# A change to a kernel

A Trainium2 kernel in raw Bass. Each change is traced through the code before it is run; then its result is given, and at the end why.

## The inputs

The reference program's inputs, by name, type and shape:

~~~text
x: float32 [64, 128, 256]
ctx_1024: float32 [64, 128, 256]
L0_attn_in_proj_w: float32 [1288, 256]
L0_attn_conv_w: float32 [768, 1, 4]
L0_attn_conv_b: float32 [768]
L0_attn_norm_w: float32 [512]
L0_attn_out_proj_w: float32 [256, 512]
L0_attn_dt_bias: float32 [8]
L0_attn_A_log: float32 [8]
L0_attn_D_param: float32 [8]
L0_xattn_Wq: float32 [256, 256]
L0_xattn_bq: float32 [256]
L0_xattn_Wk: float32 [256, 256]
L0_xattn_bk: float32 [256]
L0_xattn_Wv: float32 [256, 256]
L0_xattn_bv: float32 [256]
L0_xattn_Wo: float32 [256, 256]
L0_xattn_bo: float32 [256]
L0_ffn_wf: float32 [256, 256]
L0_ffn_uf: float32 [256, 256]
L0_ffn_bf: float32 [256]
L0_ffn_wi: float32 [256, 256]
L0_ffn_ui: float32 [256, 256]
L0_ffn_bi: float32 [256]
L0_ffn_wc: float32 [256, 256]
L0_ffn_uc: float32 [256, 256]
L0_ffn_bc: float32 [256]
L0_ffn_wo: float32 [256, 256]
L0_ffn_uo: float32 [256, 256]
L0_ffn_bo: float32 [256]
L0_ffn_in_c: float32 [256]
L1_attn_w_q: float32 [256, 256]
L1_attn_w_k: float32 [256, 64]
L1_attn_w_v: float32 [256, 64]
L1_attn_w_o: float32 [256, 256]
L1_attn_g: float32 [256]
L1_xattn_Wq: float32 [256, 256]
L1_xattn_bq: float32 [256]
L1_xattn_Wk: float32 [256, 256]
L1_xattn_bk: float32 [256]
L1_xattn_Wv: float32 [256, 256]
L1_xattn_bv: float32 [256]
L1_ffn_gate_w: float32 [8, 256]
L1_ffn_lb_bias: float32 [8]
L1_ffn_expert_gate_w: float32 [8, 128, 256]
L1_ffn_expert_up_w: float32 [8, 128, 256]
L1_ffn_expert_down_w: float32 [8, 256, 128]
L1_ffn_shared_gate_w: float32 [256, 256]
L1_ffn_shared_up_w: float32 [256, 256]
L1_ffn_shared_down_w: float32 [256, 256]
~~~

## The kernel

This version passes the check below. Parts that the changes do not touch are left out, as marked.

~~~python
from contextlib import ExitStack, contextmanager
import numpy as np
import concourse.bass as bass
from concourse import mybir
P = 128
D = 256
DI = 512
NH = 8
HD = 64
CONV = 4
XBC = DI + 2 * P
HEADS = 16
# ... lines 13 to 46 left out
SIGNALS = {
# ... lines 48 to 54 left out
    "layer0": """
# ... lines 56 to 58 left out
        m_cur m_xn m_tr m_xnT m_xbc m_raw m_tap m_conv2 m_conv m_z m_ztanh m_zg m_xtanh m_xbcs
        m_xtr m_g m_xt m_xdt m_xd m_gm m_cum m_rel m_exp m_M m_y m_yx m_y2 m_ss m_seed m_rs
# ... lines 61 to 87 left out
def decoder(nc, args, xo_dram, cum_dram, table, out):
# ... lines 89 to 95 left out
    with ExitStack() as stack:
        def sb(name, shape, dt=F32):
            return stack.enter_context(nc.sbuf_tensor(name, shape, dt))
        S = {name: stack.enter_context(nc.semaphore(name))
             for name in ["const_loaded"] + [f"x_loaded{c}" for c in range(8)]}
# ... lines 101 to 108 left out
        bank = [stack.enter_context(nc.psum_tensor(f"bank{k}", [P, 512], F32)) for k in range(8)]
        def past(count):
            return not isinstance(count, int) or count > 0
# ... lines 112 to 146 left out
        TAB = 3 * NH + 2
        tab = sb("tab", [P, NB * TAB])
        tab3 = tab[:, :].rearrange("p (b n) -> p b n", n=TAB)
        w_dt = sb("w_dt", [P, 2, NH])
# ... lines 151 to 177 left out
        expA = small_cols("expA", NH)
        dtb = small_cols("dtb", NH)
        dpar = small_cols("dpar", NH)
# ... lines 181 to 314 left out
        dt_stage = work[0:NH, 512:512 + D]
        bo2_in = work[:, 768:768 + D]
        CHUNK = max(1, NB // 8)
        with phase("consts") as block:
# ... lines 319 to 328 left out
            def _(e):
# ... lines 330 to 332 left out
                for c in range(2):
                    last = e.transpose(bank[4][:, c * NH:c * NH + NH], dt_stage[:, c * P:c * P + P],
                                       ident[0:NH, 0:NH])
# ... lines 336 to 338 left out
                for k in range(2):
                    last = mm3(e, bank[5][:, 0:D], (bvr[:, 0, k:k + 1].to_broadcast([P, P]),
                                                    bvr[:, 1, k:k + 1].to_broadcast([P, P])),
# ... lines 342 to 344 left out
            def _(e):
                for dst, src in ((cw, conv_w.rearrange("(j p) o k -> p j (o k)", p=P)),
# ... lines 347 to 358 left out
                                 (dt_stage, in_proj[DI + XBC:DI + XBC + NH, :])):
# ... lines 360 to 363 left out
                e.activation(w_dt[:, :, :], bank[4][:, 0:2 * NH].rearrange("p (k n) -> p k n", k=2), ACT.Copy)\
# ... lines 365 to 368 left out
            def _(e):
# ... lines 370 to 379 left out
                e.tensor_copy(d_state[:, :, :], inc.unsqueeze(2).to_broadcast([P, 2, P])).then_inc(S["start_state"], 1)
# ... lines 381 to 388 left out
        mean_all, rstd_all = tab3[:, :, 3 * NH], tab3[:, :, 3 * NH + 1]
# ... lines 390 to 392 left out
        def heads_of(a):
            return a.rearrange("p (b h) -> p b h", h=NH)
        with phase("steps") as block:
            @block.sync
            def _(e):
                e.wait_ge(S["p_kept"], 1)
                e.dma_start(cum_dram.rearrange("(k c) (h t) -> (c h) k t", k=NT // CR, h=NH),
# ... lines 400 to 402 left out
            def _(e):
# ... lines 404 to 429 left out
                def norm(b, k):
                    if past(b - 3): e.wait_ge(S["p_tr"], b - 3)
                    e.tensor_scalar(pxn[k], x_res[:, ds(b * D, D)], tab[:, ds(b * TAB + 3 * NH, 1)],
                                    tab[:, ds(b * TAB + 3 * NH + 1, 1)], ALU.subtract, ALU.mult)\
# ... lines 434 to 441 left out
                link(e.tensor_tensor(heads_of(v), heads_of(dt_bank[:, 0:NT]),
                                     dtb.unsqueeze(1).to_broadcast([P, NB, NH]), ALU.add))
# ... lines 444 to 447 left out
                e.tensor_copy(tab3[:, :, 2 * NH:3 * NH], heads_of(dt))
                link(e.tensor_tensor(heads_of(nd), heads_of(dt), expA.unsqueeze(1).to_broadcast([P, NB, NH]),
                                     ALU.mult))
                e.tensor_copy(tab3[:, :, 0:NH], heads_of(nd)).then_inc(S["p_nd"], 1)
                e.wait_ge(S["p_cum"], 1)
                e.tensor_copy(tab3[:, :, NH:2 * NH], heads_of(cum_bank[:, 0:NT]))
            @block.tensor
            def _(e):
# ... lines 456 to 461 left out
                def dt_of(b, k):
                    e.wait_ge(S["p_xnT"], b + 1)
                    for c in range(2):
                        last = e.matmul(dt_bank[:, ds(b * NH, NH)], pxT[k][:, c * P:c * P + P], w_dt[:, c, :],
# ... lines 466 to 507 left out
        m_xdt_ = wk(DI)
        m_xD = m_xt_
        m_E = wk(NH * P).rearrange("p (h t) -> p h t", t=P)
# ... lines 511 to 515 left out
        c_dec, c_dt = cur[:, NH:2 * NH], cur[:, 2 * NH:3 * NH]
# ... lines 517 to 534 left out
        def head_cols(blk, odd, g):
            return blk * NH + 2 * g + odd
        def attention_stage(pre, qT, kT, vx, kv_of, Pb, PT, rT, sc_banks, pt_bank, o_bank, o_free):
# ... lines 538 to 563 left out
            def inverse(e, b):
# ... lines 565 to 568 left out
                e.tensor_copy(a_wide.rearrange("p (h d) -> p h d", d=DH),
                              a_ri.unsqueeze(2).to_broadcast([P, HEADS, DH])).then_inc(S[pre + "_rinv"], 1)
# ... lines 571 to 619 left out
        with phase("layer0") as block:
            @block.sync
            def _(e):
                def load_sums(b):
                    if past(b): e.wait_ge(S["m_y"], 2 * b)
# ... lines 625 to 647 left out
            def _(e):
# ... lines 649 to 666 left out
                def m_tokens(b):
# ... lines 668 to 670 left out
                    last.then_inc(S["m_xtr"], 1)
                    e.matmul(bank[0][:, 0:P], m_acc[:, 4, :], m_acc[:, 5, :], start=True, stop=True)\
                        .then_inc(S["m_g"], 1)
                def m_mix(b, half):
                    e.wait_ge(S["m_M"], 2 * b + 1 + half)
                    if half == 0:
                        e.wait_ge(S["m_xdt"], b + 1)
                        e.wait_ge(S["m_gm"], b + 1)
                    for h in range(4 * half, 4 * half + 4):
                        last = e.matmul(bank[0][:, h * HD:h * HD + HD], m_E[:, h, :],
                                        m_xdt_[:, h * HD:h * HD + HD], start=True, stop=True)
                    last.then_inc(S["m_y"], 1)
# ... lines 683 to 753 left out
                        r_forget_input(b)
                    b = i - 3
                    if live(b):
                        att0["turn"](e, b, 0)
                        att0["scores"](e, b, 1)
                        att0["turn"](e, b, 1)
                    b = i - 1
                    if live(b):
                        m_tokens(b)
                    b = i - 5
                    if live(b):
                        r_candidate_out(b)
                    b = i - 3
                    if live(b):
                        att0["turn"](e, b, 2)
                    b = i - 1
                    if live(b):
                        m_mix(b, 0)
                        m_mix(b, 1)
                    b = i - 3
                    if live(b):
                        att0["turn"](e, b, 3)
                    b = i - 2
                    if live(b):
                        c_transpose(b)
                    b = i
                    if live(b):
                        m_transpose(b)
                    b = i - 3
                    if live(b):
                        att0["turn_inverse"](e, b)
                    b = i - 1
                    if live(b):
                        m_turn(b)
                    b = i - 2
                    if live(b):
                        c_project(b)
                    b = i - 3
                    if live(b):
                        att0["values"](e, b)
                    b = i
                    if live(b):
                        m_project(b)
                    b = i - 2
                    if live(b):
                        c_turn_qk(b)
                pipeline(e, 5, step)
            @block.scalar
            def _(e):
                def hi(pre, b, dst, src, *free):
                    e.wait_ge(S[pre + "_tr"], b + 1)
                    for user in free:
                        if past(b): e.wait_ge(S[user], b)
                    e.activation(dst, src, ACT.Copy).then_inc(S[pre + "_hi"], 1)
                def take_T(ready, b, dst, src, done, *free):
                    e.wait_ge(S[ready], b + 1)
                    for user in free:
                        if past(b): e.wait_ge(S[user], b)
                    e.activation(dst, src, ACT.Copy).then_inc(S[done], 1)
                def m_taps(b):
                    e.wait_ge(S["m_xbc"], b + 1)
                    if past(b): e.wait_ge(S["m_xbcs"], b)
                    if past(b): e.wait_ge(S["m_ytr"], b)
                    if past(b): e.wait_ge(S["m_ss"], b)
                    e.activation(m_raw_[:, 0:4, :], bank[1][:, :].rearrange("p (j t) -> p j t", t=P), ACT.Copy)
                    e.activation(m_raw_[:, 4:6, :], bank[0][:, 0:2 * P].rearrange("p (j t) -> p j t", t=P), ACT.Copy)\
                        .then_inc(S["m_raw"], 1)
                    e.wait_ge(S["m_raw"], b + 1)
                    if past(b): e.wait_ge(S["m_g"], b)
                    if past(b): e.wait_ge(S["m_xtr"], b)
                    for j in range(6):
                        last = e.activation(m_acc[:, j, :], m_raw_[:, j, :], ACT.Identity,
                                            bias=cb[:, j:j + 1], scale=cw[:, j, CONV - 1:CONV])
                    last.then_inc(S["m_tap"], 1)
                def m_gate(b):
                    e.wait_ge(S["m_z"], b + 1)
                    if past(b): e.wait_ge(S["m_y2"], b)
                    e.activation(m_zg_, bank[2][:, :], ACT.Tanh, scale=0.5).then_inc(S["m_ztanh"], 1)
                def m_silu(b):
                    e.wait_ge(S["m_conv"], b + 1)
# ... lines 834 to 841 stand in the diff
                    e.activation(m_E[:, 4 * half:4 * half + 4, :], m_E[:, 4 * half:4 * half + 4, :], ACT.Exp,
                                 scale=-1.0).then_inc(S["m_exp"], 1)
                def m_square(b):
                    e.wait_ge(S["m_y2"], b + 1)
                    if past(b): e.wait_ge(S["m_rs"], b)
                    e.activation(m_E[:, 0:4, :].rearrange("p h t -> p (h t)"), m_y_, ACT.Square, accum_out=m_ss_)\
                        .then_inc(S["m_ss"], 1)
                def m_yhi(b):
                    e.wait_ge(S["m_ytr"], b + 1)
                    if past(b): e.wait_ge(S["m_out"], b)
                    e.activation(m_yT[:, 0], bank[1][:, :].rearrange("p (k t) -> p k t", t=P), ACT.Copy)\
                        .then_inc(S["m_yhi"], 1)
                def c_values(b):
                    e.wait_ge(S["c_kb"], b + 1)
                    if past(b): e.wait_ge(S["c_pv"], b)
                    e.activation(c_vx.rearrange("p (h d) -> p h d", d=VX)[:, :, 0:DH], bank[5][:, D:2 * D].rearrange("p (h d) -> p h d", d=DH), ACT.Copy)\
                        .then_inc(S["c_v"], 1)
                def c_heads(b):
                    e.wait_ge(S["c_qtr"], b + 1)
                    if past(4 * b): e.wait_ge(S["c_sc"], 4 * b)
                    e.activation(c_kT_, bank[3][:, D:2 * D].rearrange("p (k t) -> p k t", k=2), ACT.Copy)\
                        .then_inc(S["c_kT"], 1)
                    for odd, mask in enumerate(c_masks):
                        e.activation(c_qT[:, odd], bank[3][:, 0:D].rearrange("p (k t) -> p k t", k=2),
                                     ACT.Copy, scale=mask).then_inc(S["c_qT"], 1)
                def c_ohi(b):
                    e.wait_ge(S["c_o"], b + 1)
                    if past(b): e.wait_ge(S["c_proj"], b)
                    e.activation(c_oT[:, 0], c_o_.rearrange("p (k t) -> p k t", k=2), ACT.Copy)\
                        .then_inc(S["c_ohi"], 1)
                def r_gates(b):
                    e.wait_ge(S["r_fi"], b + 1)
                    if past(b): e.wait_ge(S["r_d"], b)
                    for j in range(4):
                        e.activation(r_tfi_[:, j, :], bank[7][:, j * P:j * P + P], ACT.Tanh, scale=0.5,
                                     bias=gb[:, j:j + 1]).then_inc(S["r_tfi"], 1)
                def r_candidate(b):
                    e.wait_ge(S["r_go"], b + 1)
                    for j in range(2):
                        e.activation(r_tg_[:, j, :], bank[7][:, j * P:j * P + P], ACT.Tanh,
                                     bias=gb[:, 4 + j:5 + j]).then_inc(S["r_tg"], 1)
                    if past(16 * b): e.wait_ge(S["r_store"], 16 * b)
                    e.activation(r_xo_[:, :], bank[7][:, D:2 * D], ACT.Copy).then_inc(S["r_xo"], 1)
                def step(i):
                    b = i - 3
                    if live(b):
                        att0["exponents"](e, b, 2)
                        att0["exponents"](e, b, 3)
                        att0["take"](e, b, 2)
                    b = i - 5
                    if live(b):
                        r_candidate(b)
                    b = i - 3
                    if live(b):
                        att0["take"](e, b, 3)
                    b = i - 2
                    if live(b):
                        hi("c", b, c_T[:, 0], bank[3][:, :].rearrange("p (k t) -> p k t", k=4), "c_kv")
                    b = i - 3
                    if live(b):
                        att0["take_inverse"](e, b)
                    b = i - 1
                    if live(b):
                        m_square(b)
                    b = i
                    if live(b):
                        take_T("m_tr", b, m_xT, bank[0][:, 0:D].rearrange("p (k t) -> p k t", k=2), "m_xnT",
                               "m_xbc", "m_z")
                    b = i - 1
                    if live(b):
                        m_yhi(b)
                    b = i - 3
                    if live(b):
                        c_ohi(b)
                    b = i
                    if live(b):
                        m_exp(b, 0)
                    b = i - 2
                    if live(b):
                        c_values(b)
                        c_heads(b)
                    b = i
                    if live(b):
                        m_taps(b)
                    b = i - 4
                    if live(b):
                        take_T("r_tr", b, r_T, bank[7][:, 0:D].rearrange("p (k t) -> p k t", k=2), "r_xnT", "r_go")
                    b = i - 2
                    if live(b):
                        att0["exponents"](e, b, 0)
                    b = i
                    if live(b):
                        m_gate(b)
                        m_exp(b, 1)
                    b = i - 2
                    if live(b):
                        att0["exponents"](e, b, 1)
                    b = i
                    if live(b):
                        m_silu(b)
                    b = i - 2
                    if live(b):
                        att0["take"](e, b, 0)
                    b = i - 4
                    if live(b):
                        r_gates(b)
                    b = i - 2
                    if live(b):
                        att0["take"](e, b, 1)
                    b = i
                    if live(b):
                        m_tokens(b)
                pipeline(e, 5, step)
            @block.vector
            def _(e):
                def lo(pre, b, dst, src, high):
                    e.wait_ge(S[pre + "hi"], b + 1)
                    e.tensor_tensor(dst, src, high.bitcast(F32), ALU.subtract).then_inc(S[pre + "lo"], 1)
                def apply_norm(pre, b, dst, src, mean, rstd):
                    e.tensor_scalar(dst, src, mean, rstd, ALU.subtract, ALU.mult).then_inc(S[pre + "_xn"], 1)
                def m_current(b):
                    if past(b): e.wait_ge(S["m_rel"], 2 * b)
                    if past(b): e.wait_ge(S["m_xdt"], b)
                    e.tensor_scalar(cur, tab[:, ds(b * TAB, TAB)], 1.0, None, ALU.mult).then_inc(S["m_cur"], 1)
                    e.wait_ge(S["m_cur"], b + 1)
                    if past(b): e.wait_ge(S["m_tr"], b)
                    apply_norm("m", b, m_xn_, x_res[:, ds(b * D, D)], cur[:, 3 * NH:3 * NH + 1],
                               cur[:, 3 * NH + 1:3 * NH + 2])
                def m_convolve(b):
                    e.wait_ge(S["m_tap"], b + 1)
                    for k in range(1, CONV):
                        if k > 1:
                            e.wait_ge(S["m_conv2"], 2 * b + k - 1)
                        for j in range(6):
                            last = e.scalar_tensor_tensor(
                                out=m_acc[:, j, k:P], in0=m_raw_[:, j, 0:P - k],
                                scalar=cw[:, j, CONV - 1 - k:CONV - k], in1=m_acc[:, j, k:P],
                                op0=ALU.mult, op1=ALU.add)
                        last.then_inc(S["m_conv2" if k < CONV - 1 else "m_conv"], 1)
                def m_silu(b):
                    e.wait_ge(S["m_xtanh"], b + 1)
                    e.scalar_tensor_tensor(out=m_acc, in0=m_raw_, scalar=1.0, in1=m_acc,
                                           op0=ALU.add, op1=ALU.mult).then_inc(S["m_xbcs"], 1)
                def m_gate(b):
                    e.wait_ge(S["m_ztanh"], b + 1)
                    e.scalar_tensor_tensor(out=m_zg_, in0=m_zg_, scalar=1.0, in1=bank[2][:, :],
                                           op0=ALU.add, op1=ALU.mult).then_inc(S["m_zg"], 1)
                def m_masked(b):
# ... lines 990 to 995 stand in the diff
                    for h in range(4 * half, 4 * half + 4):
                        last = e.tensor_scalar(m_E[:, h, :], m_E[:, h, :], c_dec[:, h:h + 1], 0.0,
                                               ALU.subtract, ALU.max)
                    last.then_inc(S["m_rel"], 1)
                def m_weights(b, half):
                    e.wait_ge(S["m_exp"], 2 * b + 1 + half)
                    part = m_E[:, 4 * half:4 * half + 4, :]
                    if half == 0:
                        e.wait_ge(S["m_gm"], b + 1)
                    e.tensor_tensor(part, part, m_Gm.unsqueeze(1).to_broadcast([P, 4, P]), ALU.mult)\
                        .then_inc(S["m_M"], 1)
                def m_gated(b):
                    e.wait_ge(S["m_y"], 2 * b + 2)
                    e.wait_ge(S["m_xd"], b + 1)
                    e.wait_ge(S["m_zg"], b + 1)
                    if past(b): e.wait_ge(S["m_ytr"], b)
                    e.tensor_tensor(m_y_, bank[0][:, :], m_xD, ALU.add).then_inc(S["m_yx"], 1)
                    e.wait_ge(S["m_yx"], b + 1)
                    e.tensor_tensor(m_y_, m_y_, m_zg_, ALU.mult).then_inc(S["m_y2"], 1)
                def m_root(b):
                    e.wait_ge(S["m_ss"], b + 1)
                    e.tensor_scalar(m_ss_, m_ss_, float(4 * DI * EPS), None, ALU.add).then_inc(S["m_seed"], 1)
                    if past(b): e.wait_ge(S["m_x1"], b)
                    rsqrt_seed(e, "m", b, m_ss_, m_xh_, m_t_, m_r_)
                def m_ylow(b):
                    e.wait_ge(S["m_yhi"], b + 1)
                    e.tensor_tensor(m_yT[:, 1], bank[1][:, :].rearrange("p (k t) -> p k t", t=P),
                                    m_yT[:, 0].bitcast(F32), ALU.subtract).then_inc(S["m_ylo"], 1)
                def m_residual(b):
                    e.wait_ge(S["m_out"], b + 1)
                    e.wait_ge(S["m_rs"], b + 1)
                    e.scalar_tensor_tensor(out=x_res[:, ds(b * D, D)], in0=bank[2][:, 0:D], scalar=m_r_, in1=x_res[:, ds(b * D, D)],
                                           op0=ALU.mult, op1=ALU.add).then_inc(S["m_x1"], 1)
                def c_norm(b):
                    e.wait_ge(S["c_rs"], b + 1)
                    if past(b): e.wait_ge(S["c_tr"], b)
                    apply_norm("c", b, c_xn_, x_res[:, ds(b * D, D)], c_cols[1][:, 0:1], c_cols[5])
                def c_bias(b):
                    e.wait_ge(S["c_kv"], b + 1)
                    e.tensor_tensor(c_qk[:, D:2 * D], bank[5][:, 0:D], bqk_row[:, D:2 * D], ALU.add)\
                        .then_inc(S["c_kb"], 1)
                    e.tensor_tensor(c_qk[:, 0:D], bank[4][:, 0:D], bqk_row[:, 0:D], ALU.add).then_inc(S["c_qb"], 1)
                def c_rotate(b):
                    e.wait_ge(S["c_rot"], b + 1)
                    e.tensor_tensor(c_qk.rearrange("p (h d) -> p h d", d=DH), c_qk.rearrange("p (h d) -> p h d", d=DH),
                                    const[:, C_COS:C_COS + DH].unsqueeze(1).to_broadcast([P, 2 * HEADS, DH]),
                                    ALU.mult).then_inc(S["c_cos"], 1)
                    e.wait_ge(S["c_cos"], b + 1)
                    e.tensor_tensor(c_rot_, c_rot_, c_qk, ALU.add).then_inc(S["c_qr"], 1)
                def c_residual(b):
                    e.wait_ge(S["c_proj"], b + 1)
                    e.wait_ge(S["c_x1b"], b + 1)
                    e.tensor_tensor(x_res[:, ds(b * D, D)], bank[6][:, D:2 * D], x_res[:, ds(b * D, D)], ALU.add).then_inc(S["c_x2"], 1)
                def r_norm(b):
                    e.wait_ge(S["r_rs"], b + 1)
                    if past(b): e.wait_ge(S["r_tr"], b)
                    apply_norm("r", b, r_xn_, x_res[:, ds(b * D, D)], r_cols[1][:, 0:1], r_cols[5])
                def r_update(b):
                    e.wait_ge(S["r_tfi"], 4 * b + 4)
                    e.scalar_tensor_tensor(out=r_tfi_[:, 0:2, :], in0=r_tfi_[:, 0:2, :], scalar=1.0,
                                           in1=d_state[:, :, :], op0=ALU.add, op1=ALU.mult).then_inc(S["r_a"], 1)
                    e.wait_ge(S["r_tg"], 2 * b + 2)
                    e.scalar_tensor_tensor(out=r_tfi_[:, 2:4, :], in0=r_tfi_[:, 2:4, :], scalar=1.0,
                                           in1=r_tg_[:, :, :], op0=ALU.add, op1=ALU.mult).then_inc(S["r_b"], 1)
                    e.wait_ge(S["r_b"], b + 1)
                    e.scalar_tensor_tensor(out=d_state[:, :, :], in0=r_tfi_[:, 0:2, :], scalar=0.5,
                                           in1=r_tfi_[:, 2:4, :], op0=ALU.mult, op1=ALU.add)\
                        .then_inc(S["r_d"], 1)
                e.memset(c_vx, 0.0)
                def step(i):
                    b = i - 1
                    if live(b):
                        m_weights(b, 1)
                    b = i - 4
                    if live(b):
                        row_statistics(e, "r", b, x_res[:, ds(b * D, D)], r_cols, ("c_x2", b + 1))
                    b = i - 2
                    if live(b):
                        c_norm(b)
                    b = i
                    if live(b):
                        m_current(b)
                    b = i - 3
                    if live(b):
                        att0["inverse"](e, b)
                    b = i - 1
                    if live(b):
                        m_gated(b)
                    b = i - 2
                    if live(b):
                        lo("c_", b, c_T[:, 1], bank[3][:, :].rearrange("p (k t) -> p k t", k=4), c_T[:, 0])
                    b = i - 1
                    if live(b):
                        m_root(b)
                    b = i - 4
                    if live(b):
                        r_norm(b)
                    b = i - 1
                    if live(b):
                        m_ylow(b)
                    b = i - 2
                    if live(b):
                        c_bias(b)
                    b = i - 5
                    if live(b):
                        r_update(b)
                    b = i - 3
                    if live(b):
                        att0["normalise"](e, b, c_o_)
                    b = i - 2
                    if live(b):
                        c_rotate(b)
                    b = i
                    if live(b):
                        m_relative(b, 0)
                    b = i - 3
                    if live(b):
                        lo("c_o", b, c_oT[:, 1], c_o_.rearrange("p (k t) -> p k t", k=2), c_oT[:, 0])
                    b = i
                    if live(b):
                        m_relative(b, 1)
                    b = i - 1
                    if live(b):
                        m_residual(b)
                        row_statistics(e, "c", b, x_res[:, ds(b * D, D)], c_cols, ("m_x1", b + 1))
                    b = i - 2
                    if live(b):
                        att0["maximum"](e, b, 0)
                        att0["maximum"](e, b, 1)
                    b = i
                    if live(b):
                        m_convolve(b)
                        m_gate(b)
                        m_silu(b)
                    b = i - 3
                    if live(b):
                        c_residual(b)
                    b = i - 2
                    if live(b):
                        att0["maximum"](e, b, 2)
# ... lines 1136 to 1141 stand in the diff
            @block.gpsimd
            def _(e):
# ... lines 1144 to 1154 stand in the diff
                    e.wait_ge(S["c_kb"], b + 1)
                    e.wait_ge(S["c_qb"], b + 1)
                    if past(b): e.wait_ge(S["c_qtr"], b)
                    e.tensor_tensor(c_rot_.rearrange("p (h o d) -> p h o d", o=2, d=DH // 2),
                                    c_qk.rearrange("p (h o d) -> p h o d", o=2, d=DH // 2)[:, :, ::-1, :],
                                    const[:, C_SIN:C_SIN + DH].rearrange("p (o d) -> p o d", o=2).unsqueeze(1)
                                    .to_broadcast([P, 2 * HEADS, 2, DH // 2]), ALU.mult).then_inc(S["c_rot"], 1)
                def add_bias(b):
                    e.wait_ge(S["c_xn"], b + 1)
                    e.tensor_tensor(x_res[:, ds(b * D, D)], x_res[:, ds(b * D, D)], bo2_row, ALU.add).then_inc(S["c_x1b"], 1)
                def newton(pre, b, xh_, t_, y_):
                    rsqrt_newton(e, pre, b, xh_, t_, y_)
                def step(i):
                    b = i - 2
                    if live(b):
                        rotate(b)
                    b = i - 1
                    if live(b):
                        newton("m", b, m_xh_, m_t_, m_r_)
                    b = i - 3
                    if live(b):
                        add_bias(b)
                    b = i - 1
                    if live(b):
                        newton("c", b, *c_cols[3:])
                    b = i
                    if live(b):
                        scale_tokens(b)
                    b = i - 3
                    if live(b):
                        newton("r", b, *r_cols[3:])
                pipeline(e, 3, step)
        layer0_weights.close()
        w1r = sb("w1r", [P, 15360], F32R)
        w1p = sb("w1p", [P, 2048])
        w_sqkv = parts_view(w1r, 0, 2, D + 2 * KV * DH)
        w_so = parts_view(w1r, 1536, 2, D)
        w_gu = parts_view(w1r, 0, 2, 10 * 2 * P)
        w_dn = parts_view(w1r, 10240, 10, D)
        w_uo = plain_view(w1p, 0, 2, D)
        w_dq = plain_view(w1p, 512, 2, D)
        w_dk = plain_view(w1p, 1024, 2, D)
        w_dv = plain_view(w1p, 1536, 2, D)
        v_row, dbv_row = rows[:, 0:D], rows[:, D:2 * D]
        NQ = D + 2 * KV * DH
        qkv_stage = work[:, 0:2 * NQ].rearrange("p (k n) -> p k n", k=2)
        so_stage = work[:, 768:768 + 2 * D].rearrange("p (k n) -> p k n", k=2)
        gate_stage = work[0:E, 1280:1280 + D]
        jobs1 = []
        for r in range(2):
            jobs1 += [(uo[r * P:(r + 1) * P, :], D, plain(w_uo, r * P), 0.5, None),
                      (d_Wq[r * P:(r + 1) * P, :], D, plain(w_dq, r * P), 1.0, None),
                      (d_Wk[r * P:(r + 1) * P, :], D, plain(w_dk, r * P), 1.0, None),
                      (d_Wv[r * P:(r + 1) * P, :], D, plain(w_dv, r * P), 1.0, None)]
        w1 = weights("w1", work[:, 2048:6144], jobs1)
        with phase("between") as block:
            @block.sync
            def _(e):
                for dst, src in ((qkv_stage[:, :, 0:D], s_wq.rearrange("(k p) n -> p k n", p=P)),
                                 (qkv_stage[:, :, D:D + KV * DH], s_wk.rearrange("(k p) n -> p k n", p=P)),
                                 (qkv_stage[:, :, D + KV * DH:NQ], s_wv.rearrange("(k p) n -> p k n", p=P)),
                                 (so_stage, s_wo.rearrange("(k p) n -> p k n", p=P)),
                                 (gcol, s_g.rearrange("(j p) -> p j", p=P)),
                                 (dbq, d_bq.rearrange("(j p) -> p j", p=P)),
                                 (dbk, d_bk.rearrange("(j p) -> p j", p=P)),
                                 (dbv_row, d_bv.partition_broadcast(P)), (lbb, lb_bias.partition_broadcast(P)),
                                 (gate_stage, gate_w)):
                    with nc.allow_non_contiguous_dma(reason="small vectors, once"):
                        e.dma_start(dst, src).then_inc(S["l1_small"], 16)
                w1[0](e)
            @block.tensor
            def _(e):
                w1[1](e)
                e.wait_ge(S["l1_small"], 160)
                for c in range(2):
                    last = e.transpose(bank[4][:, c * E:c * E + E], gate_stage[:, c * P:c * P + P], ident[0:E, 0:E])
                last.then_inc(S["w1_tr"], 1)
                e.wait_ge(S["w1_lo"], len(jobs1))
                project32(e, bank[5][:, 0:D], d_state[:, :, :], w_uo, 2, 0, D).then_inc(S["b_v"], 1)
            @block.scalar
# ... lines 1235 to 1283 left out
        att1 = attention_stage("s", s_qT_, s_kT_.unsqueeze(1).to_broadcast([P, 2, P]), s_vx, lambda h: h % KV,
                               s_P, s_PT, s_rT_, [bank[2], bank[3]], bank[4], bank[1], "s_x4")
        with phase("layer1") as block:
# ... lines 1287 to 1503 left out
            def _(e):
# ... lines 1505 to 1524 left out
                def s_rotary(b):
# ... lines 1526 to 1528 left out
                    e.tensor_tensor(s_qr_[:, 0:D].rearrange("p (h d) -> p h d", d=DH),
                                    bank[0][:, 0:D].rearrange("p (h d) -> p h d", d=DH),
                                    rf.unsqueeze(1).to_broadcast([P, HEADS, DH]), ALU.mult).then_inc(S["s_qr"], 1)
                    for r in range(2):
                        n = D + r * KV * DH
                        last = e.tensor_tensor(s_qr_[:, n:n + KV * DH].rearrange("p (h d) -> p h d", d=DH),
                                               bank[0][:, D:D + KV * DH].rearrange("p (h d) -> p h d", d=DH),
                                               rf.unsqueeze(1).to_broadcast([P, KV, DH]), ALU.mult)
# ... lines 1537 to 1559 left out
                def g_norm(b):
                    e.wait_ge(S["g_rs"], b + 1)
                    e.tensor_scalar(tab[:, ds(b * TAB + 3 * NH, 1)], g_cols[1][:, 0:1], 1.0, None, ALU.mult)
                    e.tensor_scalar(tab[:, ds(b * TAB + 3 * NH + 1, 1)], g_cols[5], 1.0, None, ALU.mult)
# ... lines 1564 to 1660 left out
        with phase("route") as block:
# ... lines 1662 to 1675 left out
            def _(e):
# ... lines 1677 to 1682 left out
                def wide(a):
                    return a.unsqueeze(2).to_broadcast([P, NB, E])
                def first_of_max(s_, max_, first_):
                    link(e.tensor_reduce(max_, s_, AX.X, ALU.max))
                    link(e.tensor_tensor(t_tmp, s_, wide(max_), ALU.is_equal))
                    link(e.tensor_tensor(t_tmp, t_tmp, const[:, C_IOTA:C_IOTA + E].unsqueeze(1).to_broadcast([P, NB, E]),
# ... lines 1689 to 1712 left out
                e.tensor_tensor(coef, t_first, t_mean[:, 0:E].unsqueeze(1).to_broadcast([P, NB, E]), ALU.mult)\
# ... lines 1714 to 1734 left out
        with phase("experts") as block:
# ... lines 1736 to 1826 left out
            def _(e):
                def norm(b, k):
# ... lines 1829 to 1831 left out
                    e.tensor_scalar(f_xn_[k], x_res[:, ds(b * D, D)], tab[:, ds(b * TAB + 3 * NH, 1)],
                                    tab[:, ds(b * TAB + 3 * NH + 1, 1)], ALU.subtract, ALU.mult)\
# ... lines 1834 to 1894 left out
def kernel(**inputs):
# ... lines 1896 to 1908 left out
    cum = nc.dram_tensor("decay_sums", (shape[0], NH * P), F32, kind="Internal").ap()
# ... lines 1910 to 1912 left out
~~~

## The check

Each version is built for the chip and then run in the instruction-level simulator with its race detector on. The run must end, and the outputs must be finite and agree with the reference within bounds. A version can fail by a data race, a semaphore race, a deadlock, NaN or inf, wrong values, a read of memory that it has not written, or a refusal by the build. The simulator fills memory that was never written with NaN and refuses most reads of bytes that still belong to an earlier tile.

## Change 1, to the kernel above

~~~diff
--- before.py
+++ after.py
@@ -834,8 +834,8 @@
                     e.activation(m_raw_, m_acc, ACT.Tanh).then_inc(S["m_xtanh"], 1)
                 def m_tokens(b):
                     e.wait_ge(S["m_xtr"], b + 1)
+                    e.wait_ge(S["m_xdt"], b + 1)
                     if past(b): e.wait_ge(S["m_yx"], b)
-                    if past(b): e.wait_ge(S["m_xdt"], b)
                     e.activation(m_xt_, bank[1][:, :], ACT.Copy).then_inc(S["m_xt"], 1)
                 def m_exp(b, half):
                     e.wait_ge(S["m_rel"], 2 * b + 1 + half)
@@ -990,6 +990,13 @@
                     e.wait_ge(S["m_g"], b + 1)
                     if past(b): e.wait_ge(S["m_M"], 2 * b)
                     e.tensor_tensor(m_Gm, bank[0][:, 0:P], upper, ALU.mult).then_inc(S["m_gm"], 1)
+                def m_scale(b):
+                    e.wait_ge(S["m_xtr"], b + 1)
+                    e.wait_ge(S["m_cur"], b + 1)
+                    if past(2 * b): e.wait_ge(S["m_y"], 2 * b)
+                    e.tensor_tensor(m_xdt_.rearrange("p (h d) -> p h d", d=HD),
+                                    bank[1][:, :].rearrange("p (h d) -> p h d", d=HD),
+                                    c_dt.unsqueeze(2).to_broadcast([P, NH, HD]), ALU.mult).then_inc(S["m_xdt"], 1)
                 def m_relative(b, half):
                     e.wait_ge(S["m_cum"], 16 * (b + 1))
                     e.wait_ge(S["m_cur"], b + 1)
@@ -1136,6 +1143,7 @@
                         att0["maximum"](e, b, 3)
                     b = i
                     if live(b):
+                        m_scale(b)
                         m_masked(b)
                         m_weights(b, 0)
                 pipeline(e, 5, step)
@@ -1144,11 +1152,6 @@
                 def scale_tokens(b):
                     x3 = m_xt_.rearrange("p (h d) -> p h d", d=HD)
                     e.wait_ge(S["m_xt"], b + 1)
-                    e.wait_ge(S["m_cur"], b + 1)
-                    if past(2 * b): e.wait_ge(S["m_y"], 2 * b)
-                    e.tensor_tensor(m_xdt_.rearrange("p (h d) -> p h d", d=HD), x3,
-                                    c_dt.unsqueeze(2).to_broadcast([P, NH, HD]), ALU.mult).then_inc(S["m_xdt"], 1)
-                    e.wait_ge(S["m_xdt"], b + 1)
                     e.tensor_tensor(m_xD.rearrange("p (h d) -> p h d", d=HD), x3,
                                     dpar.unsqueeze(2).to_broadcast([P, NH, HD]), ALU.mult).then_inc(S["m_xd"], 1)
                 def rotate(b):
~~~

### Trace

1. The diff, hunk by hunk.
   - Scalar `m_tokens`: the conditional wait `m_xdt >= b` becomes `m_xdt >= b + 1`, before the bank[1] → `m_xt_` copy.
   - Vector gains `m_scale`: waits `m_xtr >= b+1`, `m_cur >= b+1`, `m_y >= 2b`; reads bank[1] and `c_dt`, writes `m_xdt_`, increments `m_xdt`.
   - Vector `step` calls `m_scale(b)` just before `m_masked(b)`, b = i.
   - Gpsimd `scale_tokens` loses the `m_xdt_` product, its waits on `m_cur`, `m_y`, `m_xdt`, and its increment. The `dpar` product stays.

2. Operands of the new instruction. bank[1] is [128, 512] F32, viewed as 8 heads of 64; `c_dt` is `cur[:, 16:24]`, broadcast over 64. The output has 512 elements. One tensor input is in PSUM and one in SBUF; the Trainium skill's PSUM page allows VectorE at most one PSUM tensor input, so this is legal. The value matches the old one: `m_xt_` was an `ACT.Copy` of the same bank.

3. Does bank[1] hold the tokens at the read? Scalar took its copy from it after the same `m_xtr >= b+1`, incremented by the last transpose in tensor `m_tokens`. For b=0 the value is 1; for b=5 it is 6. The matmul behind it goes to bank[0].

4. Can scalar and vector touch bank[1] together? The skill states that even two reads from different engines on one bank and quadrant collide. Scalar now waits `m_xdt >= b+1`, which only the completed `m_scale(b)` gives. Scalar's earlier readers, `m_taps(b)` and `m_yhi(b-1)`, lie ahead of the tokens: vector `m_convolve(b)` needs `m_tap`, which follows `m_raw`, and vector `m_ylow(b-1)` needs `m_yhi`. Both precede `m_scale(b)` in vector's stream. No overlap remains.

5. Can tensor overwrite bank[1] under the vector read? Its next writer is the turn of `m_y_`. That data comes from `m_gated(b)`, which waits `m_xd >= b+1`; gpsimd gives that after `m_xt >= b+1`, and scalar after `m_xdt >= b+1`. The wait lines of `m_turn` are left out, but the true input is ready only at the end of this chain. `m_project(b+1)` stands behind `m_turn(b)` in tensor order.

6. `m_xdt_` overwrite. Its readers are the matmuls of `m_mix(b-1, 0/1)`; two increments per block give `m_y = 2b`. At b=1 the wait is 2, at b=5 it is 10. At b=0 `past` skips it. `m_mix(b)` waits `m_xdt >= b+1` at half 0, so the read of the new product is ordered across engines.

7. `cur` on vector. `m_scale` waits `m_cur >= b+1` for its own engine's earlier write. `m_current(b+1)` waits `m_xdt >= b+1` before rewriting, which now names vector's own product. That still covers the only `c_dt` reader printed.

8. Waits removed from gpsimd. The remaining product reads `m_xt_` and constant `dpar`; neither needs `m_cur` or `m_y`. The old inner `m_xdt` wait kept the first product's read ahead of the in-place write to `m_xD`, and that read is gone. Scalar's lost `m_xdt >= b` protected the same read. The reuse of `m_xt_` is still held by `m_yx >= b`, which comes after `m_gated(b-1)` waited for `m_xd >= b`.

9. Is there a cycle through scalar's new wait? Take b=0. Vector waits `m_xtr >= 1`; tensor sends it in step 1, before `m_mix(0)`. Vector already waited at this place for `m_g >= 1`, issued just after that. The sources needed are tap, tanh and exp work, all before scalar `m_tokens(0)`. Then `m_xdt=1`, scalar copies, gpsimd gives `m_xd=1`.

10. A middle block, b=5. Before `m_scale(5)` vector runs `maximum(3, 2)` and `maximum(3, 3)`. Tensor's `turn 0`, `scores 1`, `turn 1` for block 3 precede its `m_tokens(5)`. Scalar's exponents 0, 1 and takes 0, 1 precede scalar `m_tokens(5)`; exponents 2 and 3 follow in step 6, but the printed consumer `turn 2` is after tensor `m_tokens(5)`. `c_residual(2)` uses scalar `c_ohi(2)` and gpsimd `add_bias(2)`, both ahead in their streams. Attention bodies are left out; on the printed order nothing loops back.

11. Wait `m_y >= 10` comes from `m_mix(4, 1)` in tensor step 5, before `m_tokens(5)`. It needs `m_M=10`, from `m_weights(4, 1)` first in vector step 5. It is already met when `m_xtr` reaches 6.

12. Last block. `m_scale` runs under the same `live(b)` as scalar `m_tokens`, one `m_xdt` increment per block from one engine. Gpsimd's loop loses only its own increment, so totals stay equal and no two incrementers meet.

13. Weighing. No fault follows from the printed lines. The riskiest new access is the vector read of bank[1] beside scalar's; `e.wait_ge(S["m_xdt"], b + 1)` closes it. The residual risk is a cycle through unseen attention lines. The forecast is a pass.

Verdict before the run: it passes the check (chance of passing: 91 in 100).

### Result

The version passed the check. It also gave the right result on a Trainium2 chip.

## Why change 1 passed

A near version failed with a data race:

~~~text
PsumBankConflict: PSUM bank conflict (core 0): DVE READ(bank1) and the earlier Activation READ(bank1) both use PSUM bank 1, partitions 0-31, and nothing orders them: the earlier instruction is Activation instruction #133 and engine DVE is only synchronized with Activation instructions through #132.
Prior Instruction I-2433 : ACT Activation wait:S[m_xtr]>=1 out=[dt.float32@work_set+2048:[[11664, 128], [1, 512]]] in=[dt.float32@bank1_set:[[512, 128], [1, 512]], 0, 1, 0] func=ActivationFunctionType.Copy  update:S[m_xt]++1
[cut]
~~~

From that version to this one:

~~~diff
--- before.py
+++ after.py
@@ -835,4 +835,5 @@
                 def m_tokens(b):
                     e.wait_ge(S["m_xtr"], b + 1)
+                    e.wait_ge(S["m_xdt"], b + 1)
                     if past(b): e.wait_ge(S["m_yx"], b)
                     e.activation(m_xt_, bank[1][:, :], ACT.Copy).then_inc(S["m_xt"], 1)
~~~

The easiest place to break is bank[1]. The new `m_scale(b)` on vector reads it, and scalar `m_tokens(b)` copies the same bank, both released by `m_xtr >= b + 1`. The rule comes from the PSUM skill page: two different engines on one bank and quadrant collide, reads against reads included.

The line that keeps it right is `e.wait_ge(S["m_xdt"], b + 1)` in scalar `m_tokens`. Vector's product increments `m_xdt` on completion, so the copy starts after that read.

The near version differs in that line alone. Its message names DVE READ(bank1) against Activation I-2433, which waits only for `S[m_xtr]>=1` and updates `m_xt`: the copy of block 0. DVE was synchronized only through Activation #132, and the copy is #133.

The same wait holds the later writer back. `m_gated(b)` needs `m_xd`, gpsimd gives that after `m_xt`, and scalar gives `m_xt` after `m_xdt`. So the turn of `m_y_` has its input only when both reads are over.

In the kernel before the change only scalar read the tokens in bank[1]; gpsimd formed the product from `m_xt_` in SBUF.

The trace in hindsight. Step 4 decided it: it names the read-against-read rule and the `m_xdt` wait that the near version lacks. Recounted: at b=5 `m_y` reaches 10 through `m_mix(4, 1)`, `m_M` reaches 10 through `m_weights(4, 1)`, and tensor `m_tokens(5)` stands in step 6, after `turn` 0 and 1 of block 3. Step 5 did without the left-out waits of `m_turn`, and step 10 rested on the left-out attention bodies. The passing run settles the doubt about a cycle for the sizes run; other sizes are not run.

To carry over. When a product moves from an SBUF copy to the PSUM bank that the copy reads, check that one engine's read waits for the other's completion, since two reads of one bank and quadrant by different engines also collide.
